# A change to a kernel

A Trainium2 kernel in raw Bass. Each change is traced through the code before it is run; then its result is given, and at the end why.

## The inputs

From the reference program:

~~~python
kernel_name = 'mk_decoder_preln_d1_seqx_r4_7399e6'
~~~

The reference program's inputs, by name, type and shape:

~~~text
x: float32 [4, 512, 1024]
ctx_1024: float32 [4, 1601, 256]
mask_SxS2_ff0: float32 [512, 1601]
L0_attn_wq: float32 [1024, 1024]
L0_attn_wk: float32 [1024, 1024]
L0_attn_wv: float32 [1024, 1024]
L0_attn_wo: float32 [1024, 1024]
L0_ffn_Wq: float32 [64, 1024]
L0_ffn_Wr: float32 [48, 64]
L0_ffn_aux_keys: float32 [256, 64]
L0_ffn_aux_values: float32 [256, 1024]
L0_ffn_Wvd: float32 [64, 1024]
L0_ffn_Wvu: float32 [1024, 64]
L0_ffn_Wu1: float32 [256, 1024]
L0_ffn_bu1: float32 [256]
L0_ffn_Wu2: float32 [1, 256]
L0_ffn_bu2: float32 [1]
L0_ffn_gate_w1: float32 []
L0_ffn_gate_bias: float32 []
L0_ffn_log_rel: float32 [256]
~~~

## The kernel

This version passes the check below. Parts that the changes do not touch are left out, as marked.

~~~python
from contextlib import ExitStack
import concourse.bass as bass
from concourse import mybir
from concourse.alu_op_type import AluOpType as ALU
F32 = mybir.dt.float32
F32R = mybir.dt.float32r
ACT = mybir.ActivationFunctionType
AX = mybir.AxisListType
P = 128
B, S, C = 4, 512, 1024
H, D = 32, 32
G = 8
R = H // G
TOK = B * S
NT = TOK // P
QT = S // P
CC = C // P
KEYS = 1601
KP = 1608
# ... lines 20 to 24 left out
ITS = B * G
NS, BOT, RD, HU = 256, 64, 48, 256
class Chain:
    def __init__(self, eng, sem):
        self.eng, self.sem, self.base, self.n = eng, sem, 0, 0
    def mark(self, ins):
        ins.then_inc(self.sem, 1)
        self.n += 1
    def settle(self):
        self.eng.wait_ge(self.sem, self.base + self.n)
# ... lines 35 to 37 left out
class Kit:
    def __init__(self, nc, name):
        self.nc, self.name, self.ctx = nc, name, ExitStack()
    def sb(self, name, shape, dt=F32):
        return self.ctx.enter_context(self.nc.sbuf_tensor(f"{self.name}_{name}", shape, dt))
    def ps(self, name, shape, dt=F32):
        return self.ctx.enter_context(self.nc.psum_tensor(f"{self.name}_{name}", shape, dt))
def semaphores(nc, keep, stage, names):
    return [keep.enter_context(nc.semaphore(f"{stage}_{n}")) for n in names.split()]
def stage_a(nc, keep, x, wqkvT, rope, ident_d, qk_hi, qk_lo, v_dram):
# ... lines 48 to 58 left out
     st_out0, st_out1, v_ready, v_out0, v_out1, expo_ready) = semaphores(
# ... lines 60 to 79 left out
    with k.ctx:
        ident = k.sb("ident", [P, P])
# ... lines 82 to 87 left out
        rstd = k.sb("rstd", [P, 2])
# ... lines 89 to 101 left out
        T = k.ps("T", [P, 2, 4, P])
# ... lines 103 to 333 left out
    for it in range(last + 1):
        body(it, it % 2)
class Keys:
    def __init__(self, nc, keep, kit):
        self.raw = kit.sb("kraw", [P, KP])
        self.K = kit.sb("K", [P, 2, KP], F32R)
        self.lows = kit.sb("lows", [P, 1])
        self.raw_in, self.raw_hi, self.ready, self.lows_in = semaphores(nc, keep, "keys", "raw_in raw_hi ready lows_in")
def stage_b(nc, keep, early, ident_d, causal_d, qk_hi, qk_lo, v_dram, ao_hi, ao_lo):
    NB = R * QT
    LAG = 4
    AHEAD = LAG + 1
    RING = 8
# ... lines 347 to 359 left out
    in_q, v_in, out_q = [in0, in1], [v_in0, v_in1], [out0, out1]
    def evac_done(eng, count):
        it, n = count
        wait(eng, ev_act, it * len(ON_ACT) + sum(m < n for m in ON_ACT))
        wait(eng, ev_dve, it * (NB - len(ON_ACT)) + sum(m < n for m in range(NB) if m not in ON_ACT))
    with k.ctx:
        ident = k.sb("ident", [P, P])
        causal = k.sb("causal", [P, S])
        Q = k.sb("Q", [P, 2, R, S], F32R)
        K = k.sb("K", [P, 2, R, S], F32R)
        V = k.sb("V", [P, 2, QT, P])
        prob = k.sb("prob", [P, RING, S])
# ... lines 372 to 379 left out
        SC = k.ps("SC", [P, 3, S])
        T = k.ps("T", [P, 4, S])
        O = k.ps("O", [P, S])
        block = k.ctx.enter_context(nc.Block())
        last_it = ITS - 1
# ... lines 385 to 389 left out
        def inside(it):
            return not isinstance(it, int) or 0 <= it <= last_it
# ... lines 392 to 493 left out
        def _(act):
            def exponent(it, n, s):
                act.wait_ge(mx_done, it * NB + n + 1)
                row = prob[:, n % RING, 0:(n % QT + 1) * P]
                nc.scalar.activation(row, row, ACT.Exp,
                                     bias=nmax[:, s, n:n + 1], scale=-1.0,
# ... lines 500 to 533 left out
        def _(dve):
# ... lines 535 to 552 left out
            def scale(it):
# ... lines 554 to 579 left out
def stage_c(nc, keep, wraw, wo_in, keys, mask, mask_in, x, ident_d, ao_hi, ao_lo, x1, q2_hi, q2_lo):
    k = Kit(nc, "c")
    (const_in, neg_ready, whi_ready, wlo_ready, in0, in1, mm_done, res_ready, chain_s, var_ready, rstd_ready, xn_ready,
     xt_ready, hi_ready, lo_ready, x1_out0, x1_out1, q_out0, q_out1, expo_ready) = semaphores(
# ... lines 584 to 589 left out
    QSCALE = -1.0 / D ** 0.5
    with k.ctx:
        ident = k.sb("ident", [P, P])
# ... lines 593 to 602 left out
        rstd = k.sb("rstd", [P, 1])
# ... lines 604 to 607 left out
        T = k.ps("T", [P, 2, CC, P])
# ... lines 609 to 655 left out
        def _(act):
# ... lines 657 to 662 left out
            def high(b, qt):
                act.wait_ge(xt_ready, b * QT + qt + 1)
                wait(act, q_out[qt % 2], (b * 2 + qt // 2) * 32)
                nc.scalar.activation(QH[:, qt % 2, :, :], T[:, qt % 2, :, :], ACT.Copy,
                                     scale=QSCALE).then_inc(hi_ready, 1)
# ... lines 668 to 677 left out
        def _(dve):
# ... lines 679 to 686 left out
            def low(b, qt):
                dve.wait_ge(hi_ready, b * QT + qt + 1)
                nc.vector.scalar_tensor_tensor(out=QL[:, qt % 2, :, :], in0=T[:, qt % 2, :, :], scalar=QSCALE,
                                               in1=QH[:, qt % 2, :, :].bitcast(F32), op0=ALU.mult,
                                               op1=ALU.subtract).then_inc(lo_ready, 1)
# ... lines 692 to 753 left out
def stage_d(nc, keep, keys, mask, ffn, out_q, ctxT, ctxV, q2_hi, q2_lo, x1, x2):
    NB = R * QT
    AHEAD = 3
    NLOAD = 6
    RING = 8
# ... lines 759 to 773 left out
     pv_done, osb_ready, rinv_ready, part_ready) = semaphores(
        nc, keep, "d", "in0 in1 sc_done mx_done ex_done tr_done ev_act "
        "ev_dve pv_done osb_ready rinv_ready part_ready")
    in_q, sum_ready, stats_ready = [in0, in1], ffn.sum_ready, ffn.stats_ready
    ident, res = ffn.ident, ffn.res
    kraw, K, lows, kraw_in, kraw_hi, k_ready = keys.raw, keys.K, keys.lows, keys.raw_in, keys.raw_hi, keys.ready
# ... lines 780 to 786 left out
    def filled(use, it):
        return it * len(USES) + (1 if use == FLUSH else ORDER.index(use) + 1)
# ... lines 789 to 795 left out
    with k.ctx:
        Q = k.sb("Q", [P, 2, R, S], F32R)
        V = k.sb("V", [P, 2, KC, D])
        x1b = k.sb("x1", [P, 2, QT, P])
        prob = k.sb("prob", [P, RING, KP])
        PT = k.sb("PT", [P, 2, KC, R * P])
        nmax = k.sb("nmax", [P, 2, 2, NB])
        rsum = k.sb("rsum", [P, 2, NB])
        rinv = k.sb("rinv", [P, 2, R])
        osb = k.sb("osb", [P, R * P])
        red = k.sb("red", [P, R, D])
# ... lines 807 to 813 stand in the diff
            return it // 2 if isinstance(it, int) else (it - s) // 2
        @block.sync
        def _(sp):
            def load(it, s):
                if not (isinstance(it, int) and it == 0):
                    sp.wait_ge(k_ready, it)
                    for r in range(4):
                        sp.dma_start(kraw[32 * r:32 * r + 32, :], ctxT[bass.ds(it * D, D), :]).then_inc(kraw_in, 16)
                wait(sp, sc_done, (it - 1) * NB * 2)
                wait(sp, pv_done, (it - 1) * QT)
                wait(sp, sum_ready, (it - 1) * QT)
                for r, src in enumerate((q2_hi, q2_hi, q2_lo, q2_lo)):
                    sp.dma_start(Q[32 * r:32 * r + 32, s, :, :].bitcast(F32),
                                 src[bass.ds(it * P, P), :].rearrange("(j p) t -> p j t", p=D)).then_inc(in_q[s], 16)
# ... lines 828 to 830 left out
            def store(it, s):
                sp.wait_ge(sum_ready, (it + 1) * QT)
                sp.dma_start(x2[bass.ds(it * S, S), :].rearrange("(q p) c -> p q c", p=P),
                             res[:, s, :, :]).then_inc(out_q[s], 16)
            def body(it, s):
                if not (isinstance(it, int) and it == last_it):
                    load(it + 1, 1 - s)
                if not (isinstance(it, int) and it == 0):
# ... lines 839 to 844 stand in the diff
            store(last_it, last_it % 2)
        @block.gpsimd
        def _(pool):
            def add(it, qt, s):
                if qt == 0:
                    wait(pool, out_q[s], turn(it, s) * 16)
                    wait(pool, stats_ready, (it - 1) * QT)
                    pool.wait_ge(in_q[s], (turn(it, s) + 1) * 16 * NLOAD)
                pool.wait_ge(part_ready, it * QT + qt + 1)
                nc.gpsimd.tensor_tensor(out=res[:, s, qt, :], in0=part[:, qt % 2, :, :].rearrange("p j d -> p (j d)"),
                                        in1=x1b[:, s, qt, :], op=ALU.add).then_inc(sum_ready, 1)
            def split_keys(it, s):
                pool.wait_ge(kraw_in, (it + 1) * 64)
                wait(pool, sc_done, (it - 1) * NB * 2)
                nc.gpsimd.tensor_copy(K[:, s, :], kraw[:, :]).then_inc(kraw_hi, 1)
# ... lines 860 to 863 left out
                nc.gpsimd.tensor_tensor(out=K[:, s, :], in0=kraw[:, :], in1=K[:, s, :].bitcast(F32),
                                        op=ALU.add).then_inc(k_ready, 1)
# ... lines 866 to 874 left out
        def _(pe):
# ... lines 876 to 929 left out
            def body(it, s):
                for n in range(NB):
# ... lines 932 to 948 left out
                    if j == R - 1:
                        last_chunk(it, qt)
                        if none:
                            b = bank(("out", 0), 0)
                            for m in range(R):
                                last = nc.tensor.transpose(T[:, b, m * P:(m + 1) * P], prob[:, m, 0:P], ident[:, :])
                            last.then_inc(tr_done, 1)
                        else:
                            way_out(prev[0], prev[1], ("out", qt), it)
            pe.wait_ge(ffn.ident_in, 16)
            for n in range(AHEAD):
# ... lines 960 to 968 stand in the diff
                act.wait_ge(mx_done, (it * NB + n + 1) * 2)
                nc.scalar.activation(prob[:, n % RING, :], prob[:, n % RING, :], ACT.Exp,
                                     bias=nmax[:, s, 1, n:n + 1], scale=-1.0,
                                     accum_out=rsum[:, s, n:n + 1]).then_inc(ex_done, 1)
            def evac(it, n, g):
                qt, j = n // R, n % R
# ... lines 975 to 977 left out
                act.wait_ge(tr_done, filled(use, it))
                nc.scalar.activation(PT[:, qt % 2, 4 * g:4 * g + 4, j * P:(j + 1) * P],
                                     T[:, slot_of(use), :].rearrange("p (c t) -> p c t", t=P),
                                     ACT.Copy).then_inc(ev_act, 1)
            def evac_last(it, qt):
                act.wait_ge(tr_done, filled(("last", qt), it))
                nc.scalar.activation(PT[0:KLAST, qt % 2, KC - 1, :], T[0:KLAST, slot_of(("last", qt)), :],
                                     ACT.Copy).then_inc(ev_act, 1)
            def copy_out(it, qt):
                act.wait_ge(pv_done, it * QT + qt + 1)
                wait(act, tr_done, filled(("out", qt), it))
                nc.scalar.activation(osb[:, :], O[:, :], ACT.Copy).then_inc(osb_ready, 1)
            def body(it, s):
                last = isinstance(it, int) and it == last_it
                for n in range(NB):
# ... lines 993 to 998 left out
                    if j == R - 1 and not (isinstance(it, int) and it == 0 and qt == 0):
                        copy_out(*((it, qt - 1) if qt else (it - 1, QT - 1)))
                    evac(it, n, 2)
                    if j == R - 1:
                        evac_last(it, qt)
# ... lines 1004 to 1010 stand in the diff
                qt = n // R
                m = (it * NB + n) * 2 + half
                dve.wait_ge(sc_done, m + 1)
                if half == 0:
                    unit, j = n // R, n % R
                    u = ("last", unit - 2) if unit >= 2 else ("last", unit + 2)
                    i = it if unit >= 2 else it - 1
                    wait(dve, tr_done, filled(u, i))
                    start = 3e38
                else:
                    dve.wait_ge(mx_done, m)
                    start = nmax[:, s, 0, n:n + 1]
                cols = slice(half * 2 * KQ, (half + 1) * 2 * KQ)
                nc.vector.tensor_tensor_reduce(
                    out=prob[:, n % RING, cols].rearrange("p (c k) -> p c k", k=KQ), in0=SC[:, half, :, 0:KQ],
                    in1=mask[:, qt, cols].rearrange("p (c k) -> p c k", k=KQ), scale=1.0, scalar=start,
                    op0=ALU.add, op1=ALU.min, accum_out=nmax[:, s, half, n:n + 1]).then_inc(mx_done, 1)
            def evac(it, use):
                _, qt, j, g = use
                dve.wait_ge(tr_done, filled(use, it))
# ... lines 1031 to 1048 left out
            def body(it, s):
                last = isinstance(it, int) and it == last_it
                for n in range(NB):
# ... lines 1052 to 1069 left out
                    if j == R - 1:
                        if isinstance(it, int) and it == 0 and qt == 0:
                            dve.wait_ge(tr_done, filled(("out", 0), 0))
                            nc.vector.tensor_copy(osb0[:, :], T[:, slot_of(("out", 0)), 0:1]).then_inc(ev_dve, 1)
# ... lines 1074 to 1078 left out
            dve.wait_ge(ffn.ident_in, 16)
            for n in range(AHEAD):
                for half in range(2):
                    maxima(0, n, 0, half)
            every(dve, body, last_it)
# ... lines 1084 to 1096 stand in the diff
        self.veps = kit.sb("veps", [P, NT])
        self.rstd = kit.sb("rstd", [P, NT])
        self.less = kit.sb("less", [P, NT])
        self.more = kit.sb("more", [P, NT])
# ... lines 1101 to 1109 stand in the diff
                     .rearrange("(g q p) c -> q p g c", q=QT, p=P)[qt]).then_inc(signal, 16)
    def load_early(self, sp, out_q, x2):
        for s in range(2):
            sp.wait_ge(out_q[s], G // 2 * 16)
# ... lines 1114 to 1122 stand in the diff
        dve.wait_ge(self.sum_ready, done + 1)
        self.nc.vector.bn_stats(self.stats[:, b * QT + qt, g, :],
                                self.res[:, it % 2, qt, :]).then_inc(self.stats_ready, 1)
# ... lines 1126 to 1134 left out
    def power(self, pool, b):
        rows = slice(b * QT, (b + 1) * QT)
        if b == 0:
            pool.memset(self.expo[:, :], -0.5).then_inc(self.expo_ready, 1)
            pool.wait_ge(self.expo_ready, 1)
        pool.wait_ge(self.var_ready, b + 1)
        self.nc.gpsimd.tensor_tensor(out=self.rstd[:, rows], in0=self.veps[:, rows], in1=self.expo[:, :],
                                     op=ALU.pow).then_inc(self.rstd_ready, 1)
    def coefficients(self, dve, b):
        rows = slice(b * QT, (b + 1) * QT)
        dve.wait_ge(self.rstd_ready, b + 1)
        self.nc.vector.scalar_tensor_tensor(out=self.less[:, rows], in0=self.mv[:, rows, 0], scalar=-1.0,
                                            in1=self.rstd[:, rows], op0=ALU.mult,
                                            op1=ALU.mult).then_inc(self.mean_ready, 1)
        self.nc.vector.tensor_scalar(out=self.more[:, rows], in0=self.rstd[:, rows], scalar1=1.0, scalar2=None,
                                     op0=ALU.add)
        self.nc.vector.tensor_tensor(out=self.varh[:, rows], in0=self.mv[:, rows, 1], in1=self.rstd[:, rows],
                                     op=ALU.mult).then_inc(self.part_ready, 1)
# ... lines 1153 to 1195 stand in the diff
        y = k.sb("y", [P, 2, HU])
        sq = k.sb("sq", [P, HU])
        cube = k.sb("cube", [P, HU])
# ... lines 1199 to 1201 left out
        learn = k.sb("learn", [P, NT])
# ... lines 1203 to 1208 left out
        rs = k.sb("rs", [P, 2, NS])
        top = k.sb("top", [P, 8])
# ... lines 1211 to 1219 left out
        rws = k.sb("rws", [P, NT])
        sig = k.sb("sig", [P, NT])
        u = k.sb("u", [P, NT])
        gate = k.sb("gate", [P, NT])
        big = k.sb("big", [P, NT])
        fac = k.sb("fac", [P, NT])
        T = k.ps("T", [P, CC, P])
# ... lines 1227 to 1233 stand in the diff
            return ffn.X0[:, t, :] if t < 2 else X2[:, t - 2, :]
        def inside(t):
            return 0 <= t < NT
        @block.sync
        def _(sp):
# ... lines 1239 to 1249 stand in the diff
            for t in range(QT, NT):
                if t == LAST * QT:
                    for s in range(2):
                        sp.wait_ge(out_q[s], ITS // 2 * 16)
                load_x(t)
            for t in range(NT):
                sp.wait_ge(o_ready, 2 * t + 2)
                sp.dma_start(out[t * P:(t + 1) * P, :], tile_of(t)).then_inc(out_x, 16)
            sp.wait_ge(out_x, NT * 16)
        @block.gpsimd
        def _(pool):
            chain = Chain(pool, gate_chain)
            def uncertain(t):
                col = slice(t, t + 1)
                pool.wait_ge(sig_ready, t + 1)
                chain(nc.gpsimd.tensor_scalar(out=u[:, col], in0=sig[:, col], scalar1=1.25, scalar2=shift[:, col],
                                              op0=ALU.mult, op1=ALU.add))
                chain(nc.gpsimd.tensor_scalar(out=u[:, col], in0=u[:, col], scalar1=0.0, scalar2=5.0,
                                              op0=ALU.max, op1=ALU.min))
                chain(nc.gpsimd.tensor_scalar(out=u[:, col], in0=u[:, col], scalar1=0.5, scalar2=1.0 / 1.5,
                                              op0=ALU.subtract, op1=ALU.mult))
                chain(nc.gpsimd.tensor_scalar(out=u[:, col], in0=u[:, col], scalar1=0.0, scalar2=1.0,
                                              op0=ALU.max, op1=ALU.min))
                nc.gpsimd.tensor_scalar(out=u[:, col], in0=u[:, col], scalar1=ffn.scal[:, 1:2],
                                        scalar2=ffn.scal[:, 2:3], op0=ALU.mult, op1=ALU.add).then_inc(z_ready, 1)
            def factor(t):
                col = slice(t, t + 1)
                pool.wait_ge(g_ready, t + 1)
                chain(nc.gpsimd.tensor_scalar(out=gate[:, col], in0=gate[:, col], scalar1=0.5, scalar2=0.5,
                                              op0=ALU.mult, op1=ALU.add))
                chain(nc.gpsimd.tensor_scalar(out=big[:, col], in0=gate[:, col], scalar1=0.05, scalar2=None,
                                              op0=ALU.is_ge))
                chain(nc.gpsimd.tensor_tensor(out=gate[:, col], in0=gate[:, col], in1=big[:, col], op=ALU.mult))
                pool.wait_ge(rws_ready, t + 1)
                nc.gpsimd.tensor_tensor(out=fac[:, col], in0=gate[:, col], in1=rws[:, col],
# ... lines 1285 to 1302 stand in the diff
                wait(pe, y_ready, t)
                for c in range(CC):
                    last = nc.tensor.matmul(U[:, 0:N1], hT[:, t % 2, c, :], w1[:, c, :], start=c == 0,
                                            stop=c == CC - 1)
                last.then_inc(um_ready, 1)
            def query_t(t):
                pe.wait_ge(qsb_ready, t + 1)
                wait(pe, tv_ready, t - 1)
                nc.tensor.transpose(QV[0:BOT, 0:P], qsb[:, :], ident[:, :]).then_inc(qt_done, 1)
# ... lines 1312 to 1318 stand in the diff
            def weights_t(t):
                pe.wait_ge(w_ready, t + 1)
                wait(pe, wt_ready, t)
                for c in range(2):
                    last = nc.tensor.transpose(WT[:, c * P:(c + 1) * P], w[:, t % 2, c * P:(c + 1) * P], ident[:, :])
                last.then_inc(wt_done, 1)
            def down(t):
                pe.wait_ge(wt_ready, t + 1)
# ... lines 1327 to 1333 stand in the diff
            def up(t):
                pe.wait_ge(tv_ready, t + 1)
                if t == 0:
                    pe.wait_ge(shift_ready, 1)
                    pe.wait_ge(wul_ready, 1)
                for half in range(2):
                    wait(pe, o_ready, 2 * t + half - 1)
                    cols = slice(half * 512, (half + 1) * 512)
# ... lines 1342 to 1372 stand in the diff
                    query_t(t)
                if inside(t + 1):
                    rows_t(t + 1)
                if inside(t):
# ... lines 1377 to 1379 left out
                if inside(t - 1):
                    down(t - 1)
                if inside(t - 2):
                    up(t - 2)
# ... lines 1384 to 1397 stand in the diff
                                     scale=more[:, t:t + 1]).then_inc(xp_ready, 1)
            def copy_t(t):
                act.wait_ge(xt_ready, t + 1)
                wait(act, um_ready, t - 1)
                nc.scalar.activation(hT[:, t % 2, :, :], T[:, :, :], ACT.Copy).then_inc(ht_ready, 1)
            def query(t):
                act.wait_ge(um_ready, t + 1)
                wait(act, qt_done, t)
                nc.scalar.activation(qsb[:, :], U[:, 0:BOT], ACT.Copy).then_inc(qsb_ready, 1)
            def query_out(t):
                act.wait_ge(qt_done, t + 1)
                wait(act, ra_done, t)
                nc.scalar.activation(q[:, :], QV[0:BOT, 0:P], ACT.Copy).then_inc(q_ready, 1)
            def square(t):
                act.wait_ge(y_ready, t + 1)
                wait(act, cube_ready, t)
                nc.scalar.activation(sq[:, :], y[:, t % 2, :], ACT.Square).then_inc(sq_ready, 1)
            def tanh(t):
                act.wait_ge(cube_ready, t + 1)
                wait(act, half_ready, t - 1)
                nc.scalar.activation(th[:, t % 2, :], cube[:, :], ACT.Tanh,
                                     scale=0.7978845608028654 * 0.044715).then_inc(tanh_ready, 1)
# ... lines 1420 to 1424 left out
            def turned(t):
                act.wait_ge(wt_done, t + 1)
                wait(act, tv_done, t)
                nc.scalar.activation(wt[:, :, :].rearrange("p a b -> p (a b)"), WT[:, 0:2 * P],
                                     ACT.Copy).then_inc(wt_ready, 1)
            def lowered(t):
                act.wait_ge(tv_done, t + 1)
                wait(act, tv_ready, t)
                nc.scalar.activation(tvh[:, :], QV[:, 0:P], ACT.Copy).then_inc(tvh_ready, 1)
            def learned(t):
                act.wait_ge(learn_ready, t + 1)
                if t == 0:
                    act.wait_ge(bias_ready, 1)
                nc.scalar.activation(sig[:, t:t + 1], learn[:, t:t + 1], ACT.Tanh, bias=hbias[:, :],
                                     scale=0.5).then_inc(sig_ready, 1)
# ... lines 1440 to 1468 stand in the diff
                if t >= 1 and inside(t + 1):
                    normal(t + 1)
                if inside(t - 1):
                    weights(t - 1)
                if inside(t - 2):
                    gated(t - 2)
                if inside(t):
# ... lines 1476 to 1483 stand in the diff
                    query_out(t)
                    square(t)
# ... lines 1486 to 1499 stand in the diff
                dve.wait_ge(sq_ready, t + 1)
                wait(dve, tanh_ready, t)
                nc.vector.scalar_tensor_tensor(out=cube[:, :], in0=sq[:, :], scalar=1.0 / 0.044715,
                                               in1=y[:, t % 2, :], op0=ALU.add, op1=ALU.mult).then_inc(cube_ready, 1)
            def learned(t):
                dve.wait_ge(tanh_ready, t + 1)
                nc.vector.scalar_tensor_tensor(out=half_y[:, :], in0=th[:, t % 2, :], scalar=1.0,
                                               in1=y[:, t % 2, :], op0=ALU.add, op1=ALU.mult).then_inc(half_ready, 1)
                dve.wait_ge(half_ready, t + 1)
                nc.vector.tensor_tensor_reduce(out=drop[:, :], in0=half_y[:, :], in1=wu2, scale=0.5, scalar=0.0,
                                               op0=ALU.mult, op1=ALU.add,
                                               accum_out=learn[:, t:t + 1]).then_inc(learn_ready, 1)
            def biased_scores(t):
                dve.wait_ge(ra_done, t + 1)
                if t == 0:
                    dve.wait_ge(lr_ready, 2)
                nc.vector.tensor_tensor(out=rs[:, :, :], in0=RA[:, :, :], in1=LR[:, :, :],
                                        op=ALU.add).then_inc(rs_ready, 1)
            def low(t):
                dve.wait_ge(tvh_ready, t + 1)
                if t == 0:
                    dve.wait_ge(up_in, NUP * 16)
                wait(dve, o_done, 2 * (t - 1))
                nc.vector.scalar_tensor_tensor(out=tv[:, t % 2, :], in0=tvh[:, :].bitcast(F32), scalar=lows[:, :],
                                               in1=QV[:, 0:P], op0=ALU.mult, op1=ALU.add).then_inc(tv_ready, 1)
            def out_half(t, half):
                if half == 0:
                    dve.wait_ge(fac_ready, t + 1)
                    dve.wait_ge(xp_ready, t + 1)
                dve.wait_ge(o_done, 2 * t + half + 1)
                cols = slice(half * 512, (half + 1) * 512)
# ... lines 1531 to 1541 stand in the diff
                wait(dve, w_ready, t - 1)
# ... lines 1543 to 1549 stand in the diff
            def mean_of():
                dve.wait_ge(tot_done, 1)
                means(nc.vector.tensor_scalar(out=mean[:, :], in0=OUT[:, 0, 0:1], scalar1=1.0 / TOK, scalar2=1e-6,
# ... lines 1553 to 1557 left out
                                        op0=ALU.add).then_inc(shift_ready, 1)
            nc.vector.memset(ones[:, :], 1.0).then_inc(ones_ready, 1)
            ffn.group_stats(dve, ITS * QT - 1)
# ... lines 1561 to 1574 stand in the diff
                    learned(t - 1)
# ... lines 1576 to 1589 stand in the diff
    v_dram = nc.dram_tensor("v_dram", [ITS * S, P], F32, kind="Internal").ap()
    ao_hi = nc.dram_tensor("ao_hi", [B * C, S], F32, kind="Internal").ap()
    ao_lo = nc.dram_tensor("ao_lo", [B * C, S], F32, kind="Internal").ap()
    x1 = nc.dram_tensor("x1", [ITS * S, P], F32, kind="Internal").ap()
    x2 = nc.dram_tensor("x2", [ITS * S, P], F32, kind="Internal").ap()
    q2_hi = nc.dram_tensor("q2_hi", [B * C, S], F32, kind="Internal").ap()
    q2_lo = nc.dram_tensor("q2_lo", [B * C, S], F32, kind="Internal").ap()
    with ExitStack() as keep:
        stage_a(nc, keep, a["x"], a["wqkvT"], a["rope"], a["ident"], qk_hi, qk_lo, v_dram)
        cross, proj = Kit(nc, "cross"), Kit(nc, "proj")
        mask_in, wo_in = semaphores(nc, keep, "early", "mask_in wo_in")
        with cross.ctx:
            mask = cross.sb("mask", [P, QT, KP])
            keys = Keys(nc, keep, cross)
            with proj.ctx:
                wo = proj.sb("wo", [P, CC, C])
                wo_d, half = a["woT"].rearrange("(c p) n -> p c n", p=P), CC // 2
                early = {0: ((wo[:, :half, :], wo_d[:, :half, :], wo_in),),
                         1: ((wo[:, half:, :], wo_d[:, half:, :], wo_in),),
                         ITS - 1: (*((keys.raw[r * D:(r + 1) * D, :], a["ctxT"][0:D, :], keys.raw_in)
# ... lines 1610 to 1612 left out
                stage_b(nc, keep, early, a["ident"], a["causal"], qk_hi, qk_lo, v_dram, ao_hi, ao_lo)
                stage_c(nc, keep, wo, wo_in, keys, mask, mask_in, a["x"], a["ident"], ao_hi, ao_lo, x1,
                        q2_hi, q2_lo)
# ... lines 1616 to 1625 stand in the diff
    theta = (f(1.0) / f(10000.0) ** (np.arange(0, D, 2, dtype=f) / f(D))).astype(f)
    angle = np.outer(np.arange(S, dtype=f), theta).astype(f)
# ... lines 1628 to 1630 left out
    scale = f(-1.0 / np.sqrt(D))
    tab = np.stack([np.stack([cos * scale, sin * scale]), np.stack([cos, sin])]).astype(f)
# ... lines 1633 to 1678 left out
~~~

## The check

Each version is built for the chip and then run in the instruction-level simulator with its race detector on. The run must end, and the outputs must be finite and agree with the reference within bounds. A version can fail by a data race, a semaphore race, a deadlock, NaN or inf, wrong values, a read of memory that it has not written, or a refusal by the build. The simulator fills memory that was never written with NaN and refuses most reads of bytes that still belong to an earlier tile.

## Change 1, to the kernel above

~~~diff
--- before.py
+++ after.py
@@ -807,7 +807,9 @@
         part = k.sb("part", [P, 2, R, D])
         SC = k.ps("SC", [P, 2, 2, 512])
         T = k.ps("T", [P, 3, 512])
-        O = k.ps("O", [P, R * P])
+        O = ffn.O
+        ffn.place_tables(kraw, prob[:, 0:2, :].rearrange("p r k -> p (r k)")[:, 0:CC * NS],
+                         x1b[:, 0, :, :].rearrange("p q c -> p (q c)"))
         block = k.ctx.enter_context(nc.Block())
         last_it = ITS - 1
         def turn(it, s):
@@ -839,6 +841,11 @@
                     store(it - 1, 1 - s)
                 if it == FFN_EARLY:
                     ffn.load_early(sp, out_q, x2)
+                if it == last_it:
+                    sp.wait_ge(k_ready, ITS)
+                    sp.wait_ge(tr_done, filled(("last", QT - 2), last_it))
+                    sp.wait_ge(sum_ready, last_it * QT)
+                    ffn.load_tables(sp)
             sp.dma_start(ident[:, :], ffn.ident_d).then_inc(ffn.ident_in, 16)
             load(0, 0)
             every(sp, body, last_it)
@@ -960,9 +967,13 @@
                 for half in range(2):
                     scores(0, n, 0, half)
             every(pe, body, last_it)
+            pe.wait_ge(mx_done, ITS * NB * 2)
+            ffn.route_product(pe, SC[:, 0, 0, :])
             for r in range(4):
                 values(last_it, QT - 1, last_it % 2, r)
+            ffn.route_keys(pe, SC[:, 0, 1, :])
             way_out(last_it, QT - 1, FLUSH, ITS)
+            ffn.value_product(pe)
         @block.scalar
         def _(act):
             def exponent(it, n, s):
@@ -1004,7 +1015,10 @@
             act.wait_ge(ffn.ident_in, 16)
             exponent(0, 0, 0)
             every(act, body, last_it)
+            ffn.route_copy(act, SC[:, 0, 0, :])
+            ffn.first_rows(act)
             copy_out(last_it, QT - 1)
+            ffn.key_copy(act, SC[:, 0, 1, :])
         @block.vector
         def _(dve):
             def maxima(it, n, s, half):
@@ -1084,13 +1098,18 @@
             ffn.group_stats(dve, ITS * QT - 2)
             finish(last_it, QT - 1, last_it % 2, FLUSH, ITS)
 class Ffn:
-    def __init__(self, nc, keep, kit, ident_d, w1_d, vecs_d, scal_d):
-        self.nc, self.ident_d, self.w1_d, self.vecs_d, self.scal_d = nc, ident_d, w1_d, vecs_d, scal_d
+    NTAB, NAV, NEARLY = 3, 2, 4
+    def __init__(self, nc, keep, kit, ident_d, w1_d, scal_d, tables_d):
+        self.nc, self.ident_d, self.w1_d, self.scal_d, self.tables_d = nc, ident_d, w1_d, scal_d, tables_d
         self.ident = kit.sb("ident", [P, P])
         self.res = kit.sb("res", [P, 2, QT, P])
         self.w1 = kit.sb("w1", [P, CC, BOT + HU])
         self.X0 = kit.sb("X0", [P, 2, C])
-        self.vecs = kit.sb("vecs", [P, 3, NS])
+        self.hn0 = kit.sb("hn0", [P, C])
+        self.rk = kit.sb("rk", [RD, NS])
+        self.MK = kit.sb("MK", [BOT, 2, NS])
+        self.AV = kit.sb("AV", [P, 2, 2 * BOT])
+        self.O = kit.ps("O", [P, 512])
         self.scal = kit.sb("scal", [P, 3])
         self.stats = kit.sb("stats", [P, NT, G, 6])
         self.mv = kit.sb("mv", [P, NT, 2])
@@ -1101,9 +1120,11 @@
         self.varh = kit.sb("varh", [P, NT])
         self.expo = kit.sb("expo", [P, QT])
         (self.ident_in, self.early_in, self.sum_ready, self.stats_ready, self.mv_ready, self.var_ready,
-         self.expo_ready, self.rstd_ready, self.mean_ready, self.part_ready, self.coef_ready) = semaphores(
+         self.expo_ready, self.rstd_ready, self.mean_ready, self.part_ready, self.coef_ready, self.hn_ready,
+         self.tab_in, self.av_in, self.rk_done, self.rk_ready, self.m_done, self.m_ready, self.av_done,
+         self.av_ready) = semaphores(
             nc, keep, "ffn", "ident_in early_in sum_ready stats_ready mv_ready var_ready expo_ready rstd_ready "
-            "mean_ready part_ready coef_ready")
+            "mean_ready part_ready coef_ready hn_ready tab_in av_in rk_done rk_ready m_done m_ready av_done av_ready")
     def load_x(self, sp, t, dst, x2, signal):
         b, qt = t // QT, t % QT
         sp.dma_start(dst, x2[b * G * S:(b + 1) * G * S, :]
@@ -1114,9 +1135,49 @@
         for t in range(2):
             self.load_x(sp, t, self.X0[:, t, :].rearrange("p (g c) -> p g c", g=G), x2, self.early_in)
         sp.dma_start(self.w1[:, :, :], self.w1_d).then_inc(self.early_in, 16)
-        sp.dma_start(self.vecs[:, :, :].rearrange("p a b -> p (a b)"),
-                     self.vecs_d.partition_broadcast(P)).then_inc(self.early_in, 16)
         sp.dma_start(self.scal[:, :], self.scal_d.partition_broadcast(P)).then_inc(self.early_in, 16)
+    def place_tables(self, spare, spare_av, spare_wvd):
+        self.keysT, self.wrT, self.wr = spare[0:BOT, 0:NS], spare[0:BOT, NS:NS + RD], spare[0:RD, NS + RD:NS + RD + BOT]
+        self.avT, self.wvdT = spare_av, spare_wvd
+    def load_tables(self, sp):
+        wr_d, wrT_d, keysT_d, avT_d, wvdT_d = self.tables_d
+        for dst, src in ((self.wrT, wrT_d), (self.keysT, keysT_d), (self.wr, wr_d)):
+            sp.dma_start(dst, src).then_inc(self.tab_in, 16)
+        for dst, src in ((self.avT, avT_d.rearrange("p c n -> p (c n)")), (self.wvdT, wvdT_d.rearrange("p c n -> p (c n)"))):
+            sp.dma_start(dst, src).then_inc(self.av_in, 16)
+    def route_product(self, pe, acc):
+        pe.wait_ge(self.tab_in, self.NTAB * 16)
+        self.nc.tensor.matmul(acc[0:RD, 0:NS], self.wrT, self.keysT, start=True, stop=True).then_inc(self.rk_done, 1)
+    def route_keys(self, pe, acc):
+        pe.wait_ge(self.rk_ready, 1)
+        self.nc.tensor.matmul(acc[0:BOT, 0:NS], self.wr, self.rk[:, :], start=True, stop=True).then_inc(self.m_done, 1)
+    def value_product(self, pe):
+        pe.wait_ge(self.av_in, self.NAV * 16)
+        for m in range(2):
+            for c in range(CC):
+                last = self.nc.tensor.matmul(self.O[:, m * BOT:(m + 1) * BOT],
+                                             self.avT[:, c * NS + m * P:c * NS + (m + 1) * P],
+                                             self.wvdT[:, c * BOT:(c + 1) * BOT], start=c == 0, stop=c == CC - 1)
+        last.then_inc(self.av_done, 1)
+    def first_rows(self, act):
+        act.wait_ge(self.early_in, self.NEARLY * 16)
+        act.wait_ge(self.coef_ready, 1)
+        self.nc.scalar.activation(self.hn0[:, :], self.X0[:, 0, :], ACT.Identity, bias=self.less[:, 0:1],
+                                  scale=self.rstd[:, 0:1]).then_inc(self.hn_ready, 1)
+    def route_copy(self, act, acc):
+        act.wait_ge(self.tab_in, self.NTAB * 16)
+        self.nc.scalar.activation(self.MK[:, 1, :], self.keysT, ACT.Copy, scale=-BOT ** -0.5).then_inc(self.m_ready, 1)
+        act.wait_ge(self.rk_done, 1)
+        self.nc.scalar.activation(self.rk[:, :], acc[0:RD, 0:NS], ACT.Copy).then_inc(self.rk_ready, 1)
+    def key_copy(self, act, acc):
+        act.wait_ge(self.m_done, 1)
+        self.nc.scalar.activation(self.MK[:, 0, :], acc[0:BOT, 0:NS], ACT.Copy, scale=RD ** -0.5).then_inc(self.m_ready, 1)
+    def value_copy(self, act):
+        act.wait_ge(self.av_done, 1)
+        for twice in range(2):
+            self.nc.scalar.activation(self.AV[:, :, twice * BOT:(twice + 1) * BOT],
+                                      self.O[:, 0:2 * BOT].rearrange("p (a b) -> p a b", a=2),
+                                      ACT.Copy).then_inc(self.av_ready, 1)
     def group_stats(self, dve, done):
         it, qt = done // QT, done % QT
         b, g = it // G, it % G
@@ -1153,43 +1214,37 @@
         dve.wait_ge(self.part_ready, b + 1)
         self.nc.vector.tensor_tensor(out=self.varh[:, rows], in0=self.varh[:, rows], in1=self.rstd[:, rows],
                                      op=ALU.mult).then_inc(self.coef_ready, 1)
-def stage_e(nc, keep, ffn, out_q, wr_d, wrT_d, keysT_d, avT_d, wvdT_d, wvuT_d, low_half, x2, out):
+def stage_e(nc, keep, ffn, out_q, vecs_d, wvuT_d, low_half, x2, out):
     N1 = BOT + HU
     LAST = B - 1
     k = Kit(nc, "e")
-    (tab_in, av_in, up_in, in_x0, in_x1, in_x2, in_x3, hn_ready, xp_ready, xt_ready, ht_ready, um_ready, qsb_ready, qt_done,
-     q_ready, y_ready, sq_ready, cube_ready, tanh_ready, half_ready, learn_ready, bias_ready, neg_ready, lr_ready,
-     rk_done, rk_ready, m_done, m_ready, av_done, av_ready, wuh_ready, wul_ready, ones_ready, log_ready, tot_done,
+    (vecs_in, up_in, in_x0, in_x1, in_x2, in_x3, xp_ready, xt_ready, ht_ready, um_ready, qsb_ready, qt_done,
+     q_ready, y_ready, sq_ready, cube_ready, tanh_ready, half_ready, learn_ready, bias_ready, lr_ready,
+     wuh_ready, wul_ready, ones_ready, log_ready, tot_done,
      mean_chain, shift_ready, ra_done, rs_ready, pick_chain, pick_ready, w_ready, wt_done, wt_ready, tv_done, tvh_ready,
      tv_ready, o_done, o_ready, rws_ready, sig_ready, gate_chain, z_ready, g_ready, fac_ready, out_x) = semaphores(
-        nc, keep, "e", "tab_in av_in up_in in_x0 in_x1 in_x2 in_x3 hn_ready xp_ready xt_ready ht_ready um_ready qsb_ready "
-        "qt_done q_ready y_ready sq_ready cube_ready tanh_ready half_ready learn_ready bias_ready neg_ready lr_ready "
-        "rk_done rk_ready m_done m_ready av_done av_ready wuh_ready wul_ready ones_ready log_ready tot_done "
+        nc, keep, "e", "vecs_in up_in in_x0 in_x1 in_x2 in_x3 xp_ready xt_ready ht_ready um_ready qsb_ready "
+        "qt_done q_ready y_ready sq_ready cube_ready tanh_ready half_ready learn_ready bias_ready lr_ready "
+        "wuh_ready wul_ready ones_ready log_ready tot_done "
         "mean_chain shift_ready ra_done rs_ready pick_chain pick_ready w_ready wt_done wt_ready tv_done tvh_ready "
         "tv_ready o_done o_ready rws_ready sig_ready gate_chain z_ready g_ready fac_ready out_x")
     in_x = [in_x0, in_x1, in_x2, in_x3]
     def loaded(t):
         return (t // QT + (t % QT >= 2)) * 16
     ident, res, w1, rstd, less, more, varh = ffn.ident, ffn.res, ffn.w1, ffn.rstd, ffn.less, ffn.more, ffn.varh
-    log_rel, bu1, wu2 = ffn.vecs[:, 0, :], ffn.vecs[:, 1, :], ffn.vecs[:, 2, :]
-    NTAB, NAV, NUP, NEARLY = 3, 2, 3, 5
-    GSTEPS = 7
+    hn_ready, MK, AV, WT = ffn.hn_ready, ffn.MK, ffn.AV, ffn.O
+    NUP = 3
     with k.ctx:
         X2 = k.sb("X2", [P, NT - 2, C])
-        wr = k.sb("wr", [RD, BOT])
-        wrT = k.sb("wrT", [BOT, RD])
-        keysT = k.sb("keysT", [BOT, NS])
-        avT = k.sb("avT", [P, CC, NS])
-        wvdT = k.sb("wvdT", [P, CC, BOT])
+        vecs = k.sb("vecs", [P, 3, NS])
+        log_rel, bu1, wu2 = vecs[:, 0, :], vecs[:, 1, :], vecs[:, 2, :]
         wvuT = k.sb("wvuT", [2 * BOT, C])
         lows = k.sb("lows", [2 * BOT, 1])
-        rk = k.sb("rk", [RD, NS])
-        MK = k.sb("MK", [BOT, 2, NS])
-        AV = k.sb("AV", [P, 2, 2 * BOT])
         WUH = k.sb("WUH", [2 * BOT, C], F32R)
         WUL = k.sb("WUL", [2 * BOT, C], F32R)
         LR = k.sb("LR", [P, 2, NS])
-        hn = k.sb("hn", [P, 2, C])
+        hn1 = k.sb("hn1", [P, C])
+        hn = [ffn.hn0, hn1]
         hT = k.sb("hT", [P, 2, CC, P])
         qsb = k.sb("qsb", [P, BOT])
         q = k.sb("q", [BOT, P])
@@ -1227,7 +1282,6 @@
         U = k.ps("U", [P, 512])
         QV = k.ps("QV", [P, 512])
         RA = k.ps("RA", [P, 2, NS])
-        WT = k.ps("WT", [P, 512])
         OUT = k.ps("OUT", [P, 2, 512])
         block = k.ctx.enter_context(nc.Block())
         def tile_of(t):
@@ -1239,11 +1293,8 @@
             def load_x(t):
                 wait(sp, in_x[t % QT], loaded(t) - 16)
                 ffn.load_x(sp, t, tile_of(t).rearrange("p (g c) -> p g c", g=G), x2, in_x[t % QT])
-            for dst, src in ((wrT, wrT_d), (keysT, keysT_d), (wr, wr_d)):
-                sp.dma_start(dst[:], src).then_inc(tab_in, 16)
+            sp.dma_start(vecs[:, :, :].rearrange("p a b -> p (a b)"), vecs_d.partition_broadcast(P)).then_inc(vecs_in, 16)
             load_x(2)
-            for dst, src in ((avT, avT_d), (wvdT, wvdT_d)):
-                sp.dma_start(dst[:], src).then_inc(av_in, 16)
             load_x(3)
             for dst, src in ((wvuT[0:BOT], wvuT_d), (wvuT[BOT:2 * BOT], wvuT_d), (lows, low_half)):
                 sp.dma_start(dst[:], src).then_inc(up_in, 16)
@@ -1285,18 +1336,16 @@
                                         op=ALU.mult).then_inc(fac_ready, 1)
             ffn.power(pool, LAST)
             pool.wait_ge(shift_ready, 1)
-            for t in range(NT + 1):
-                if inside(t):
-                    uncertain(t)
-                if inside(t - 1):
-                    factor(t - 1)
+            for t in range(NT):
+                uncertain(t)
+                factor(t)
         @block.tensor
         def _(pe):
             def rows_t(t):
                 pe.wait_ge(hn_ready, t + 1)
                 wait(pe, ht_ready, t)
                 for c in range(CC):
-                    last = nc.tensor.transpose(T[:, c, :], hn[:, t % 2, c * P:(c + 1) * P], ident[:, :])
+                    last = nc.tensor.transpose(T[:, c, :], hn[t % 2][:, c * P:(c + 1) * P], ident[:, :])
                 last.then_inc(xt_ready, 1)
             def project(t):
                 pe.wait_ge(ht_ready, t + 1)
@@ -1312,7 +1361,7 @@
             def scores(t):
                 pe.wait_ge(q_ready, t + 1)
                 if t == 0:
-                    pe.wait_ge(m_ready, 2)
+                    pe.wait_ge(ffn.m_ready, 2)
                 wait(pe, rs_ready, t)
                 nc.tensor.matmul(RA[:, :, :].rearrange("p a n -> p (a n)"), q[:, :],
                                  MK[:, :, :].rearrange("p a n -> p (a n)"), start=True, stop=True).then_inc(ra_done, 1)
@@ -1327,7 +1376,7 @@
                 pe.wait_ge(q_ready, min(t + 2, NT))
                 wait(pe, tv_ready, t)
                 if t == 0:
-                    pe.wait_ge(av_ready, 2)
+                    pe.wait_ge(ffn.av_ready, 2)
                 for c in range(2):
                     last = nc.tensor.matmul(QV[:, 0:P], AV[:, c, :], wt[:, c, :], start=c == 0, stop=c == 1)
                 last.then_inc(tv_done, 1)
@@ -1342,31 +1391,14 @@
                     nc.tensor.matmul(OUT[:, half, :], tv[:, t % 2, :], WUH[:, cols], start=True, stop=False)
                     nc.tensor.matmul(OUT[:, half, :], tv[:, t % 2, :], WUL[:, cols], start=False,
                                      stop=True).then_inc(o_done, 1)
-            def route_tables():
-                pe.wait_ge(tab_in, NTAB * 16)
-                nc.tensor.matmul(WT[0:RD, 0:NS], wrT[:, :], keysT[:, :], start=True, stop=True).then_inc(rk_done, 1)
-            def route_keys():
-                pe.wait_ge(rk_ready, 1)
-                nc.tensor.matmul(RA[0:BOT, 0, :], wr[:, :], rk[:, :], start=True, stop=True).then_inc(m_done, 1)
-            def value_tables():
-                pe.wait_ge(av_in, NAV * 16)
-                for m in range(2):
-                    for c in range(CC):
-                        last = nc.tensor.matmul(WT[:, m * BOT:(m + 1) * BOT], avT[:, c, m * P:(m + 1) * P],
-                                                wvdT[:, c, :], start=c == 0, stop=c == CC - 1)
-                last.then_inc(av_done, 1)
             def total():
                 pe.wait_ge(ones_ready, 1)
                 pe.wait_ge(log_ready, 1)
                 nc.tensor.matmul(OUT[:, 0, 0:1], ones[:, :], lsum[:, :], start=True, stop=True).then_inc(tot_done, 1)
             rows_t(0)
-            route_tables()
             for t in range(NT + 2):
                 if inside(t):
                     project(t)
-                if t == 0:
-                    route_keys()
-                    value_tables()
                 if inside(t - 1):
                     weights_t(t - 1)
                 if inside(t):
@@ -1384,14 +1416,12 @@
         @block.scalar
         def _(act):
             def normal(t):
-                if t == 0:
-                    act.wait_ge(ffn.early_in, NEARLY * 16)
                 if t % QT == 0:
                     act.wait_ge(ffn.coef_ready, t // QT + 1)
                 if t >= 2:
                     act.wait_ge(in_x[t % QT], loaded(t))
                 wait(act, xt_ready, t - 1)
-                nc.scalar.activation(hn[:, t % 2, :], tile_of(t), ACT.Identity, bias=less[:, t:t + 1],
+                nc.scalar.activation(hn[t % 2][:, :], tile_of(t), ACT.Identity, bias=less[:, t:t + 1],
                                      scale=rstd[:, t:t + 1]).then_inc(hn_ready, 1)
             def base(t):
                 nc.scalar.activation(tile_of(t), tile_of(t), ACT.Identity, bias=less[:, t:t + 1],
@@ -1440,29 +1470,20 @@
             def gated(t):
                 act.wait_ge(z_ready, t + 1)
                 nc.scalar.activation(gate[:, t:t + 1], u[:, t:t + 1], ACT.Tanh, scale=0.5).then_inc(g_ready, 1)
-            def route_tables():
-                act.wait_ge(rk_done, 1)
-                nc.scalar.activation(rk[:, :], WT[0:RD, 0:NS], ACT.Copy).then_inc(rk_ready, 1)
-                nc.scalar.activation(MK[:, 1, :], keysT[:, :], ACT.Copy, scale=-BOT ** -0.5).then_inc(m_ready, 1)
+            def constants_of():
+                act.wait_ge(vecs_in, 16)
                 nc.scalar.activation(LR[:, 0, :], log_rel, ACT.Copy).then_inc(lr_ready, 1)
                 nc.scalar.activation(LR[:, 1, :], log_rel, ACT.Copy, scale=-1.0).then_inc(lr_ready, 1)
                 act.wait_ge(ffn.coef_ready, B)
                 nc.scalar.activation(logv[:, :], varh[:, :], ACT.Ln, bias=1.0, accum_out=lsum[:, :]).then_inc(log_ready, 1)
                 nc.scalar.activation(hbias[:, :], ffn.scal[:, 0:1], ACT.Copy, scale=0.5).then_inc(bias_ready, 1)
-                act.wait_ge(m_done, 1)
-                nc.scalar.activation(MK[:, 0, :], RA[0:BOT, 0, :], ACT.Copy, scale=RD ** -0.5).then_inc(m_ready, 1)
-            def value_tables():
-                act.wait_ge(av_done, 1)
-                for twice in range(2):
-                    nc.scalar.activation(AV[:, :, twice * BOT:(twice + 1) * BOT],
-                                         WT[:, 0:2 * BOT].rearrange("p (a b) -> p a b", a=2),
-                                         ACT.Copy).then_inc(av_ready, 1)
+            def up_weights():
                 act.wait_ge(up_in, NUP * 16)
                 nc.scalar.activation(WUH[:, :], wvuT[:, :], ACT.Copy).then_inc(wuh_ready, 1)
-            normal(0)
+            ffn.value_copy(act)
+            copy_t(0)
             normal(1)
-            copy_t(0)
-            route_tables()
+            constants_of()
             for t in range(NT + 2):
                 if inside(t - 1):
                     tanh(t - 1)
@@ -1476,8 +1497,6 @@
                     base(t)
                 if inside(t):
                     query(t)
-                if t == 0:
-                    value_tables()
                 if inside(t - 1):
                     turned(t - 1)
                 if inside(t):
@@ -1486,14 +1505,18 @@
                 if inside(t + 1):
                     copy_t(t + 1)
                 if inside(t - 1):
+                    learned(t - 1)
+                if t == 0:
+                    up_weights()
+                if inside(t - 1):
                     lowered(t - 1)
-                if inside(t - 1):
-                    learned(t - 1)
         @block.vector
         def _(dve):
             means = Chain(dve, mean_chain)
             picks = Chain(dve, pick_chain)
             def biased(t):
+                if t == 0:
+                    dve.wait_ge(vecs_in, 16)
                 dve.wait_ge(qsb_ready, t + 1)
                 nc.vector.tensor_tensor(out=y[:, t % 2, :], in0=U[:, BOT:N1], in1=bu1, op=ALU.add).then_inc(y_ready, 1)
             def cubed(t):
@@ -1531,11 +1554,9 @@
                 nc.vector.scalar_tensor_tensor(out=tile_of(t)[:, cols], in0=OUT[:, half, :], scalar=fac[:, t:t + 1],
                                                in1=tile_of(t)[:, cols], op0=ALU.mult,
                                                op1=ALU.add).then_inc(o_ready, 1)
-            def picked(t, between):
+            def picked(t):
                 dve.wait_ge(rs_ready, t + 1)
-                picks.mark(nc.vector.max(top[:, :], rs[:, 0, :]))
-                between(0)
-                picks.settle()
+                picks(nc.vector.max(top[:, :], rs[:, 0, :]))
                 picks(nc.vector.match_replace(rep[:, :], top[:, :], rs[:, 0, :], -3e38))
                 picks(nc.vector.tensor_scalar(out=pen[:, :], in0=rep[:, :], scalar1=-2e38, scalar2=BIG,
                                               op0=ALU.is_gt, op1=ALU.mult))
@@ -1543,7 +1564,6 @@
                 nc.vector.tensor_tensor_reduce(out=att[:, t % 2, :], in0=rs[:, 1, :], in1=pen[:, :], scale=1.0,
                                                scalar=3e38, op0=ALU.add, op1=ALU.min,
                                                accum_out=nmax[:, t:t + 1]).then_inc(pick_ready, 1)
-                between(1)
             def weighed(t):
                 dve.wait_ge(w_ready, t + 1)
                 nc.vector.reciprocal(rws[:, t:t + 1], wsum[:, t:t + 1]).then_inc(rws_ready, 1)
@@ -1561,14 +1581,9 @@
             ffn.moments(dve, LAST)
             ffn.coefficients(dve, LAST)
             for t in range(NT + 3):
-                def between(half):
-                    if inside(t - 3):
-                        out_half(t - 3, half)
-                if inside(t - 1):
-                    picked(t - 1, between)
-                else:
-                    between(0)
-                    between(1)
+                if inside(t - 3):
+                    out_half(t - 3, 0)
+                    out_half(t - 3, 1)
                 if inside(t):
                     biased(t)
                 if inside(t - 1):
@@ -1576,14 +1591,15 @@
                 if inside(t):
                     cubed(t)
                     biased_scores(t)
+                    picked(t)
                 if t == 0:
                     mean_of()
                     dve.wait_ge(wuh_ready, 1)
                     nc.vector.tensor_tensor(out=WUL[:, :], in0=wvuT[:, :], in1=WUH[:, :].bitcast(F32),
                                             op=ALU.subtract).then_inc(wul_ready, 1)
                 if inside(t - 1):
+                    low(t - 1)
                     weighed(t - 1)
-                    low(t - 1)
 def program(nc, a, out):
     qk_hi = nc.dram_tensor("qk_hi", [2 * B * C, S], F32, kind="Internal").ap()
     qk_lo = nc.dram_tensor("qk_lo", [2 * B * C, S], F32, kind="Internal").ap()
@@ -1616,10 +1632,10 @@
             feed = Kit(nc, "feed")
             out_q = semaphores(nc, keep, "d", "out0 out1")
             with feed.ctx:
-                ffn = Ffn(nc, keep, feed, a["ident"], a["w1"], a["vecs"], a["scal"])
+                ffn = Ffn(nc, keep, feed, a["ident"], a["w1"], a["scal"],
+                          (a["wr"], a["wrT"], a["keysT"], a["avT"], a["wvdT"]))
                 stage_d(nc, keep, keys, mask, ffn, out_q, a["ctxT"], a["ctxV"], q2_hi, q2_lo, x1, x2)
-                stage_e(nc, keep, ffn, out_q, a["wr"], a["wrT"], a["keysT"], a["avT"], a["wvdT"], a["wvuT"],
-                        a["low_half"], x2, out)
+                stage_e(nc, keep, ffn, out_q, a["vecs"], a["wvuT"], a["low_half"], x2, out)
 def constants():
     import numpy as np
     f = np.float32
~~~

### Trace

1. Hunks in order.
- Stage d buffers: `O` becomes `ffn.O`; `place_tables` aliases `kraw`, `prob[:, 0:2, :]` and `x1b[:, 0]`.
- SP body: at `last_it`, three waits, then `load_tables`.
- PE tail: `route_product` into SC[0,0], `route_keys` into SC[0,1], `value_product` into `ffn.O`.
- ACT tail: `route_copy`, `first_rows`, `key_copy`.
- `Ffn`: `vecs` goes; `hn0`, `rk`, `MK`, `AV`, `O` and nine semaphores come.
- Stage e: tables leave, `vecs` and `vecs_in` enter, `hn` becomes a list, `WT = ffn.O`.
- Loops: Pool joins `uncertain(t)` and `factor(t)`; ACT has a new preamble, `up_weights`, and `learned` before `lowered`; DVE runs `out_half` first, `picked(t)` in its own trip, `low` before `weighed`.

2. PSUM banks. Stage d: SC 4, T 3, `ffn.O` 1, so 8. Stage e: T 2, U 1, QV 1, RA 1, OUT 2, `ffn.O` 1, so 8. Both fit exactly.

3. SBUF in stage d, bytes per partition.
- cross: 25728 + 6432 + 12864 + 4 = 45028.
- feed: ident 512, res 4096, w1 10240, X0 8192, hn0 4096, rk 1024, MK 2048, AV 1024, scal 12, stats 3072, mv 128, five [P, NT] columns 320, expo 16, so 34780.
- stage d: Q 16384, V 3328 (KC = 13), x1b 4096, prob 51456, PT 53248, nmax 256, rsum 128, rinv 32, osb 2048, red 512, part 1024, so 132512.
- Sum 212320. The Trainium skill's SBUF page puts the usable space at about 208 KiB. That leaves a few hundred. Rounding `lows`, `scal` and `expo` up to 32 bytes costs 64 more. It fits narrowly.

4. Are aliased bytes free when the tables land? `kraw`: `k_ready` at ITS = 32 means the last split's `tensor_tensor`, the final printed reader, finished; no load of it=32 exists. `x1b[:, 0]`: it=30 uses s=0, it=31 uses s=1; `sum_ready >= 124` means all four adds of it=30 finished. `prob` slots 0 and 1: with RING 8 and NB 16 they hold n=0,1 and then n=8,9. Rows 8 to 11 are unit 2 = QT-2, and `filled(("last", QT - 2), last_it)` comes with that unit's last chunk. No n=16 exists in the last turn. Sizes: 2048 of 3216 columns, 512 of 512, 368 of 1608. All three close.

5. Can SP hang there? The waits need Pool, PE, ACT and DVE progress up to and within it=31, whose inputs SP loaded in body(30). `store(last_it)` comes later and only writes out. No cycle.

6. PE tail. `mx_done` at ITS*NB*2 = 1024 means DVE has read every SC bank, so bank 0 is free for `route_product`. `wrT` [64,48] against `keysT` [64,256] gives [48,256]; `wr` [48,64] against `rk` [48,256] gives [64,256]. `tab_in` needs 48 = three DMAs, and 48 is waited. `rk_ready` comes from ACT after its body, before `copy_out`. ACT's evacuations wait only for work in PE's body, so `values(last_it, QT - 1, ...)` does not block ACT's arrival. ACT reads bank 0, and PE writes bank 1 only after `rk_ready`, which that read raises; they are different banks as well.

7. Does `value_product` overwrite `ffn.O` before `copy_out` reads it? `way_out` precedes it and turns `osb`, which `copy_out` produces with `osb_ready`. The body of `way_out` is left out; its need for `osb` rests on the printed producer. `av_in` 32 = two DMAs. The start of group m=1 clears bank bits after group m=0 is complete, so no partial sum is lost.

8. `first_rows`: `early_in` has X0 twice, w1 and scal, so 64, and NEARLY is 4. `coef_ready >= 1` comes from batch 0 during stage d (only LAST is called in stage e's printed lines). `less[:, 0:1]` is written by an earlier DVE instruction than the `coef_ready` one, and the Trainium skill's PSUM page calls VectorE's queue strict FIFO; `rstd` is awaited by DVE. `hn_ready` becomes 1, then `normal(1)` makes 2.

9. Semaphores: stage e loses ten and gains `vecs_in`; `Ffn` gains nine. The total is unchanged, and both tuples match their name strings. `GSTEPS`, `NEARLY` and `neg_ready` have no remaining printed use in stage e.

10. Does `weights_t(0)` overwrite `ffn.O` while `value_copy` reads it? `weights_t(0)` waits `w_ready >= 1`, raised by ACT's `weights(0)` in trip 1; `value_copy` is first on ACT, whose queue is also strict FIFO. `down(0)` waits `ffn.av_ready` 2 and `scores(0)` waits `m_ready` 2, which are `route_copy` plus `key_copy`. Stage e's DMAs into former `prob` bytes follow the end of stage d's Block, while `value_product` is last on PE; the ordering there rests on the Block boundary.

11. Stage e start. PE `rows_t(0)` has `hn_ready` 1, `copy_t(0)` follows, `normal(1)` gives 2 for `rows_t(1)`. `constants_of` waits `vecs_in` and `coef_ready` B, which DVE and Pool produce without ACT. DVE trip 0: `biased(0)` waits `vecs_in`; `picked(0)` follows `biased_scores(0)`; `wuh_ready` comes from `up_weights` in ACT trip 0, whose earlier items need `y_ready` and `qt_done`, already available. No cycle.

12. Middle trip t=5. DVE: `out_half(2)` needs `fac_ready` 3 and `o_done` 5 and 6; PE did `up(2)` in trip 4, and Pool `factor(2)` needs `gated(2)` in ACT trip 4 and `weighed(2)` in DVE trip 3. `picked(5)` waits `w_ready` 4, so `weights(3)` has read att slot 1. ACT `learned(4)` needs DVE `learned(4)`, before `cubed(5)`. `low(4)` needs `lowered(4)`, from `down(4)`, which waits `q_ready` 6 by `query_out(5)`. No step waits on its own successor.

13. Pool merged: `factor(t)` needs `gated(t)` in ACT trip t+2, which needs `uncertain(t)`, which needs `learned(t)` in trip t+1. `uncertain(t+1)` waits `learned(t+1)`, later in trip t+2. Last: `gated(15)` in trip 17 = NT+1, within `range(NT + 2)`; `out_half(15)` in DVE trip 18, within `range(NT + 3)`.

14. Removing `between`: `picks(...)` still waits after `max`, before `match_replace`. `rs` is rewritten by `biased_scores(t+1)` after `picked(t)`, as the order already was: its `ra_done` wait follows `q_ready`, which ACT raises after `weights(t)` has waited for `pick_ready`.

15. No fault followed through. The riskiest new access is the avT DMA into `prob` slots 0 and 1, closed by `sp.wait_ge(tr_done, filled(("last", QT - 2), last_it))`; next are the few hundred spare bytes. The forecast is a pass.

Verdict before the run: it passes the check (chance of passing: 80 in 100).

### Result

The version passed the check. It also gave the right result on a Trainium2 chip.

## Why change 1 passed

A near version failed with a data race:

~~~text
RaceCondition: Single-core race (core 0)
READ(cross_kraw) without proper synchronization with prior op WRITE(cross_kraw) that updates ffn_tab_in to 32, but this READ only waited on ffn_tab_in >= 0. The prior op is SDMA packets on HWDGE queue of SP (qSPDynamicHW) engines 0,1,2,3,4,5,6,7,8,9,10,11,12,13,14,15 (#1038 on engine 0).
Prior Instruction I-16682 :  SP DMACopy out=[dt.float32@cross_kraw_set:[[1608, 64], [1, 256]]] in=[dt.float32@in_keysT_set:[[256, 64], [1, 256]]] queue=qSPDynamicHW mode=Copy oob_is_err=True cce_op=AluOpType.bypass single_packet=False ant_dge_precooked=False  update:S[ffn_tab_in]+=16
[cut]
~~~

From that version to this one:

~~~diff
--- before.py
+++ after.py
@@ -1166,4 +1166,5 @@
                                   scale=self.rstd[:, 0:1]).then_inc(self.hn_ready, 1)
     def route_copy(self, act, acc):
+        act.wait_ge(self.tab_in, self.NTAB * 16)
         self.nc.scalar.activation(self.MK[:, 1, :], self.keysT, ACT.Copy, scale=-BOT ** -0.5).then_inc(self.m_ready, 1)
         act.wait_ge(self.rk_done, 1)
~~~

The easiest place to break was the first reader of the aliased table bytes on ACT. `place_tables` puts `keysT` into `kraw`, and SP's `load_tables` fills it by DMA, raising `tab_in` by 16 for each of three transfers. In `route_copy`, the first activation reads `self.keysT` into `MK[:, 1, :]` before ACT waits on `rk_done`, so PE's own wait on `tab_in` in `route_product` does not yet cover ACT. The line that keeps it right is `act.wait_ge(self.tab_in, self.NTAB * 16)`, 48, directly before that read.

The near version lacks only this line. Its message names the write `I-16682`, a DMACopy from `in_keysT_set` into `cross_kraw` that brings `ffn_tab_in` to 32 (the second of the three transfers), and a READ of `cross_kraw` that "only waited on ffn_tab_in >= 0". The printed lines identify that read as the `keysT` activation. The rule, that the reading engine must be ordered behind the full DMA count, comes from the message and from the Trainium skill's DMA page, under which only the full increment means that the data has landed. In the removed code the copy of `keysT` followed `act.wait_ge(rk_done, 1)`, which PE raised only after its `tab_in` wait. The move of the copy ahead of `rk_done` made ACT's own wait necessary.

The trace in hindsight. The forecast was right, but no step tested the read that the near version exposes. Step 6 checked `tab_in` 48 for PE only ("`tab_in` needs 48 = three DMAs, and 48 is waited"). Step 10 named `route_copy` merely as a source of `m_ready`. Step 4 tested whether the old bytes were free, not who reads the new ones.
Step 9's count holds on a recount: "stage e loses ten and gains `vecs_in`; `Ffn` gains nine. The total is unchanged". Stage e loses `tab_in`, `av_in`, `hn_ready`, `neg_ready`, `rk_done`, `rk_ready`, `m_done`, `m_ready`, `av_done`, `av_ready`, ten, and gains one; with nine in `Ffn` the total is indeed unchanged. Step 7 rested on the left-out `way_out`; the pass settles it and the narrow fit in step 3.

To carry over. When a copy of DMA-loaded data moves ahead of the cross-engine wait that used to cover it, check that the reading engine is still ordered behind the full DMA count before that read, by its own wait or by a signal that another engine raises after such a wait.
